# A change to a kernel

A Trainium2 kernel in Tile for eight cores. Each change is traced through the code before it is run; then its result is given, and at the end why.

## The inputs

From the reference program:

~~~python
kernel_name = 'mk_adaln_d1_jaxref_r8_b4ba29'
~~~

The reference program's inputs, by name, type and shape, before any split over the cores:

~~~text
L0_attn_u: bfloat16 [1, 2048, 128]
L0_attn_log_A: bfloat16 [128]
L0_attn_W_B: bfloat16 [128, 128]
L0_attn_b_B: bfloat16 [128]
L0_attn_W_C: bfloat16 [128, 128]
L0_attn_b_C: bfloat16 [128]
L0_attn_W_D: bfloat16 [128, 128]
L0_attn_b_D: bfloat16 [128]
L0_attn_log_dt: bfloat16 [1]
L0_ffn_router_w: bfloat16 [160, 128]
L0_ffn_expert_bias: bfloat16 [160]
L0_ffn_w_gate: bfloat16 [160, 64, 128]
L0_ffn_w_down: bfloat16 [160, 128, 64]
L0_ffn_w_gate_shared: bfloat16 [64, 128]
L0_ffn_w_down_shared: bfloat16 [128, 64]
L0_c: bfloat16 [1, 128]
L0_wmod: bfloat16 [128, 768]
~~~

## The kernel

This version passes the check below.

~~~python
import numpy as np
import concourse.bass as bass
from concourse import mybir
BF = mybir.dt.bfloat16
F32 = mybir.dt.float32
AF = mybir.ActivationFunctionType
ALU = mybir.AluOpType
RG = [list(range(8))]
EPS = 1e-5
SHARD = ("core_a", "core_b", "hbm")
def input_shard_spec():
    return {"L0_attn_u": (None, SHARD, None), "L0_ffn_w_gate": (None, SHARD, None)}
def bc(ap, n):
    return ap.unsqueeze(1).broadcast_to([ap.shape[0], n, ap.shape[1]])
def carry_table():
    t = np.zeros((8, 16), np.float32)
    for c in range(8):
        for j in range(8):
            t[c, j] = 256 * max(c - 1 - j, 0)
            t[c, 8 + j] = 1.0 if j < c else 0.0
    return np.ascontiguousarray(np.broadcast_to(t[:, None, :], (8, 128, 16))).reshape(8 * 128, 16)
def kernel(tc, ins, outs):
    nc = tc.nc
    table = nc.inline_tensor(carry_table(), name="carry_table")
    with (
        tc.sbuf_pool(name="w", bufs=1) as w,
        tc.sbuf_pool(name="hp", bufs=7) as hp,
        tc.psum_pool(name="ap", bufs=1) as accp,
        tc.manual_schedule(),
    ):
        body(tc, nc, ins, outs[0], table, w, hp, accp)
def body(tc, nc, ins, out, table, w, hp, accp):
    V, S, T, G, D = nc.vector, nc.scalar, nc.tensor, nc.gpsimd, nc.sync
    WG, WD = ins["L0_ffn_w_gate"], ins["L0_ffn_w_down"]
    al = w.tile([128, 8, 1], F32, name="al")
    wgT = [w.tile([128, 8, 2, 128], BF, name="wgT%d" % k) for k in range(4)]
    rem = w.tile([128, 8, 4, 128], BF, name="rem")
    S.preload_act_table_set("natural_log_exp_and_others")
    pid = S.partition_id()
    x = w.tile([128, 2, 128], BF, name="x")
    D.dma_start(out=x[:], in_=ins["L0_attn_u"][0].rearrange("(p j) d -> p j d", j=2))
    cols = w.tile([128, 5], BF, name="cols")
    D.dma_start(out=cols[:, 0:1], in_=ins["L0_c"][0:1, :].rearrange("a d -> d a"))
    wmod = w.tile([128, 768], BF, name="wmod")
    D.dma_start(out=wmod[:], in_=ins["L0_wmod"][:, :])
    wB = w.tile([128, 128], BF, name="wB")
    D.dma_start(out=wB[:], in_=ins["L0_attn_W_B"][:, :])
    wC = w.tile([128, 128], BF, name="wC")
    D.dma_start(out=wC[:], in_=ins["L0_attn_W_C"][:, :])
    wD = w.tile([128, 128], BF, name="wD")
    D.dma_start(out=wD[:], in_=ins["L0_attn_W_D"][:, :])
    wgl = w.tile([128, 10, 128], BF, name="wgl")
    D.dma_start(out=wgl[:, 0:8, :], in_=WG[0:128])
    wd = w.tile([128, 128, 64], BF, name="wd")
    cuts = [5 * q for q in range(8)] + [40 + 8 * q for q in range(12)]
    for a, b in zip(cuts, cuts[1:]):
        D.dma_start(out=wd[:, a:b, :], in_=WD[0:128, a:b, :])
    D.dma_start(out=wgl[:, 8:10, :], in_=WG[128:160].rearrange("e (g s) h -> (e g) s h", s=2))
    ctab = w.tile([128, 16], F32, name="ctab")
    S.dma_start(out=ctab[:], in_=table[bass.ds(pid * 128, 128), :])
    rows = w.tile([1, 320], BF, name="rows")
    identf = w.tile([128, 128], F32, name="identf")
    G.memset(identf[:], 0.0)
    G.affine_select(out=identf[:], in_=identf[:], compare_op=ALU.not_equal, fill=1.0, base=0,
                    pattern=[[-1, 128]], channel_multiplier=1)
    G.dma_start(out=cols[:, 2:3], in_=ins["L0_attn_log_A"][:].unsqueeze(1))
    G.dma_start(out=cols[:, 1:2], in_=ins["L0_attn_log_dt"][:].unsqueeze(0).broadcast_to([128, 1]))
    G.dma_start(out=rows[0:1, 0:128], in_=ins["L0_attn_b_B"][:].unsqueeze(0))
    G.dma_start(out=rows[0:1, 160:320], in_=ins["L0_ffn_expert_bias"][:].unsqueeze(0))
    G.dma_start(out=cols[:, 3:4], in_=ins["L0_attn_b_C"][:].unsqueeze(1))
    G.dma_start(out=cols[:, 4:5], in_=ins["L0_attn_b_D"][:].unsqueeze(1))
    iota = w.tile([128, 256], F32, name="iota")
    G.iota(iota[:], pattern=[[1, 256]], base=1, channel_multiplier=0, allow_small_or_imprecise_dtypes=True)
    rw = w.tile([80, 2, 128], BF, name="rw")
    G.dma_start(out=rw[:], in_=ins["L0_ffn_router_w"][:, :].rearrange("(p j) h -> p j h", j=2))
    wgs = w.tile([64, 128], BF, name="wgs")
    G.dma_start(out=wgs[:], in_=ins["L0_ffn_w_gate_shared"][:, :])
    wds = w.tile([128, 64], BF, name="wds")
    G.dma_start(out=wds[:], in_=ins["L0_ffn_w_down_shared"][:, :])
    onesb = w.tile([128, 256], BF, name="onesb")
    V.memset(onesb[:], 1.0)
    eps = w.tile([128, 1], F32, name="eps")
    V.memset(eps[:], EPS)
    onesf = w.tile([128, 128], F32, name="onesf")
    V.memset(onesf[:], 1.0)
    identb = w.tile([128, 128], BF, name="identb")
    V.tensor_copy(out=identb[:], in_=identf[:])
    y = [accp.tile([128, 128], F32, tag="AB"[j], name="y%d" % j) for j in range(2)]
    def stats(src, tag):
        st = w.tile([128, 2, 6], F32, name="st" + tag)
        mv = w.tile([128, 2, 2], F32, name="mv" + tag)
        for j in range(2):
            V.bn_stats(out=st[:, j, :], in_=src[j])
        for j in range(2):
            V.bn_aggr(out=mv[:, j, :], in_=st[:, j, :])
        rs = w.tile([128, 2], F32, name="rs" + tag)
        S.activation(rs[:], mv[:, :, 1], AF.Ln, bias=eps[:])
        S.activation(rs[:], rs[:], AF.Exp, scale=-0.5)
        return mv, rs
    def normalize(src, dst, mv, rs, tag):
        nm = w.tile([128, 1], F32, name="nm" + tag)
        V.scalar_tensor_tensor(out=nm[:], in0=mv[:, 1, 0:1], scalar=-1.0, in1=rs[:, 1:2], op0=ALU.mult, op1=ALU.mult)
        S.activation(dst[1][:], src[1], AF.Identity, bias=nm[:], scale=rs[:, 1:2])
        V.tensor_scalar(out=dst[0][:], in0=src[0], scalar1=mv[:, 0, 0:1], scalar2=rs[:, 0:1],
                        op0=ALU.subtract, op1=ALU.mult)
    early = tc.collective(replica_groups=RG, shared_outs=[al[:], rem[:]] + [t[:] for t in wgT], sems=6)
    cc = early.__enter__()
    with tc.psum_pool(name="pp", bufs=1) as pp:
        warm = pp.tile([128, 128], F32, tag="p5", name="warm")
        def keep_warm(n):
            for _ in range(n):
                T.matmul(warm[:], lhsT=onesb[:, 0:128], rhs=onesb[:, 0:128], start=True, stop=True)
        keep_warm(27)
        silf = w.tile([128, 1], F32, name="silf")
        S.activation(silf[:], cols[:, 0:1], AF.Exp, scale=-1.0)
        mv1, rs1 = stats([x[:, 0, :], x[:, 1, :]], "1")
        V.tensor_scalar(out=silf[:], in0=silf[:], scalar1=1.0, scalar2=None, op0=ALU.add)
        V.reciprocal(out=silf[:], in_=silf[:])
        sil = w.tile([128, 2], BF, name="sil")
        V.tensor_tensor(out=sil[:, 0:1], in0=silf[:], in1=cols[:, 0:1], op=ALU.mult)
        V.scalar_tensor_tensor(out=sil[:, 1:2], in0=silf[:], scalar=cols[:, 0:1], in1=sil[:, 0:1],
                               op0=ALU.mult, op1=ALU.subtract)
        xn = [w.tile([128, 128], F32, name="xn%d" % j) for j in range(2)]
        normalize([x[:, 0, :], x[:, 1, :]], xn, mv1, rs1, "1")
        modp = pp.tile([128, 6, 2], F32, tag="p0", name="modp")
        for k in range(6):
            T.matmul(modp[:, k, :], lhsT=wmod[:, k * 128:(k + 1) * 128], rhs=sil[:], start=True, stop=True)
        mod = w.tile([128, 6], F32, name="mod")
        V.tensor_reduce(out=mod[:], in_=modp[:], axis=mybir.AxisListType.X, op=ALU.add)
        sa, ca, ga, sb, cb, gb = (mod[:, k:k + 1] for k in range(6))
        V.tensor_scalar(out=mod[:, 1::3], in0=mod[:, 1::3], scalar1=1.0, scalar2=None, op0=ALU.add)
        wbt = pp.tile([128, 128], BF, tag="p1", name="wbt")
        T.transpose(wbt[:], wB[:], identb[:])
        wBT = w.tile([128, 128], BF, name="wBT")
        S.copy(out=wBT[:], in_=wbt[:])
        tx = []
        for j in range(2):
            tx.append(pp.tile([128, 128], F32, tag="p%d" % (2 + j), name="tx"))
            T.transpose(tx[j][:], xn[j][:], identf[:])
        dtA = w.tile([128, 2], F32, name="dtA")
        S.activation(dtA[:], cols[:, 1:3], AF.Exp)
        hT = w.tile([128, 256], BF, name="hT")
        V.tensor_scalar(out=hT[:, 0::2], in0=tx[0][:], scalar1=ca, scalar2=sa, op0=ALU.mult, op1=ALU.add)
        S.activation(hT[:, 1::2], tx[1][:], AF.Identity, bias=sa, scale=ca)
        nega = w.tile([128, 1], F32, name="nega")
        V.scalar_tensor_tensor(out=nega[:], in0=dtA[:, 0:1], scalar=-1.0, in1=dtA[:, 1:2], op0=ALU.mult, op1=ALU.mult)
        abar = w.tile([128, 1], F32, name="abar")
        S.activation(abar[:], nega[:], AF.Exp)
        keep_warm(2)
        bu = pp.tile([128, 256], F32, tag="p4", name="bu")
        T.matmul(bu[:], lhsT=rows[0:1, 0:128], rhs=onesb[0:1, :], start=True, stop=False)
        T.matmul(bu[:], lhsT=wBT[:], rhs=hT[:], start=False, stop=True)
        sg = w.tile([128, 2], F32, name="sg")
        gab = mod[:, 2::3]
        V.tensor_scalar(out=sg[:], in0=gab, scalar1=0.0, scalar2=2.0, op0=ALU.is_ge, op1=ALU.mult)
        V.scalar_tensor_tensor(out=gab, in0=gab, scalar=-1.0, in1=gab, op0=ALU.mult, op1=ALU.max)
        V.tensor_scalar(out=gab, in0=gab, scalar1=0.25, scalar2=None, op0=ALU.max)
        V.scalar_tensor_tensor(out=gab, in0=sg[:], scalar=-1.0, in1=gab, op0=ALU.add, op1=ALU.mult)
        bsum = w.tile([128, 1], F32, name="bsum")
        G.tensor_tensor(out=bsum[:], in0=cols[:, 3:4], in1=cols[:, 4:5], op=ALU.add)
        diag = w.tile([128, 128], F32, name="diag")
        G.tensor_scalar(out=diag[:], in0=identf[:], scalar1=bsum[:], scalar2=ga, op0=ALU.mult, op1=ALU.mult)
        xs = w.tile([128, 256], F32, name="xs")
        V.tensor_tensor_scan(out=xs[:], data0=abar[:].broadcast_to([128, 256]), data1=bu[:], initial=0.0,
                             op0=ALU.mult, op1=ALU.add)
        inc = cc.remote_dma_broadcast_einops(al[:], xs[:, 255:256], remote_sem=cc.sems[0], repeat="R p f -> S p R f")
        wT = w.tile([128, 8, 128], BF, name="wT")
        rT = w.tile([128, 4, 128], BF, name="rT")
        def flip(tag, k0):
            tp = pp.tile([128, 4, 128], BF, tag=tag, name="tp")
            for k in range(4):
                T.transpose(tp[:, k, :], wgl[:, k0 + k, :], identb[:])
            S.copy(out=wT[:, k0:k0 + 4, :], in_=tp[:])
        def send(k):
            return cc.remote_dma_broadcast_einops(
                wgT[k][:].rearrange("p r s e -> p r (s e)"), wT[:, 2 * k:2 * k + 2, :].rearrange("p s e -> p (s e)"),
                remote_sem=cc.sems[1 + k], repeat="R p f -> S p R f")
        wCs = w.tile([128, 128], F32, name="wCs")
        V.tensor_scalar(out=wCs[:], in0=wC[:], scalar1=ga, scalar2=dtA[:, 0:1], op0=ALU.mult, op1=ALU.mult)
        wDs = w.tile([128, 128], BF, name="wDs")
        V.tensor_scalar(out=wDs[:], in0=wD[:], scalar1=ga, scalar2=None, op0=ALU.mult)
        apow = w.tile([128, 256], F32, name="apow")
        coef = w.tile([128, 8], F32, name="coef")
        S.activation(apow[:], iota[:], AF.Exp, scale=nega[:])
        S.activation(coef[:], ctab[:, 0:8], AF.Exp, scale=nega[:])
        V.tensor_tensor(out=coef[:], in0=coef[:], in1=ctab[:, 8:16], op=ALU.mult)
        for j in range(2):
            T.matmul(y[j][:], lhsT=identb[:], rhs=x[:, j, :], start=True, stop=False)
        flip("p0", 0)
        flip("p4", 4)
        incs = [send(0), send(1)]
        tcf = pp.tile([128, 128], F32, tag="p2", name="tcf")
        T.transpose(tcf[:], wCs[:], identf[:])
        tdb = pp.tile([128, 128], BF, tag="p3", name="tdb")
        T.transpose(tdb[:], wDs[:], identb[:])
        wCT = w.tile([128, 128], F32, name="wCT")
        V.tensor_copy(out=wCT[:], in_=tcf[:])
        wDT = w.tile([128, 128], BF, name="wDT")
        V.tensor_copy(out=wDT[:], in_=tdb[:])
        for j in range(2):
            T.matmul(y[j][:], lhsT=onesf[:], rhs=diag[:], start=False, stop=False)
        for j in range(2):
            T.matmul(y[j][:], lhsT=xs[:, j::2], rhs=wCT[:], start=False, stop=False)
            T.matmul(y[j][:], lhsT=hT[:, j::2], rhs=wDT[:], start=False, stop=False)
        gbi = w.tile([128, 1], F32, name="gbi")
        V.reciprocal(out=gbi[:], in_=gb)
        dgs = w.tile([128, 2, 128], F32, name="dgs")
        G.tensor_scalar(out=dgs[:, 0, :], in0=identf[:], scalar1=gb, scalar2=None, op0=ALU.mult)
        G.tensor_scalar(out=dgs[:, 1, :], in0=identf[:], scalar1=gbi[:], scalar2=None, op0=ALU.mult)
        cc.wait_inc(cc.sems[0], inc, acquire=[al[:]])
        carry = w.tile([128, 1], F32, name="carry")
        cj = w.tile([128, 8], F32, name="cj")
        V.scalar_tensor_tensor(out=cj[:], in0=al[:, :, 0], scalar=1.0, in1=coef[:], op0=ALU.mult, op1=ALU.mult,
                               accum_out=carry[:])
        wcc = w.tile([128, 128], F32, name="wcc")
        V.tensor_scalar(out=wcc[:], in0=wCT[:], scalar1=carry[:], scalar2=None, op0=ALU.mult)
        for j in range(2):
            T.matmul(y[j][:], lhsT=apow[:, j::2], rhs=wcc[:], start=False, stop=True)
        ts = pp.tile([128, 512], BF, tag="p1", name="ts")
        for j in range(2):
            T.transpose(ts[:, 192 + 80 * j:272 + 80 * j], rw[:, j, :], identb[0:80, 0:80])
        T.transpose(ts[:, 0:64], wgs[:], identb[0:64, 0:64])
        T.transpose(ts[0:64, 64:192], wds[:], identb[:])
        wgsT = w.tile([128, 64], BF, name="wgsT")
        S.copy(out=wgsT[:], in_=ts[:, 0:64])
        wdsT = w.tile([64, 128], BF, name="wdsT")
        S.copy(out=wdsT[:], in_=ts[0:64, 64:192])
        mv2, rs2 = stats([y[0][:], y[1][:]], "2")
        gbp = pp.tile([128, 2, 128], F32, tag="p0", name="gbp")
        T.matmul(gbp[:].rearrange("p a b -> p (a b)"), lhsT=onesf[:], rhs=dgs[:].rearrange("p a b -> p (a b)"),
                 start=True, stop=True)
        keep_warm(8)
        rwT = w.tile([128, 160], F32, name="rwT")
        V.tensor_copy(out=rwT[:].rearrange("h (p j) -> h j p", j=2), in_=ts[:, 192:352].rearrange("h (j p) -> h j p", j=2))
        xn2 = [w.tile([128, 128], F32, name="xn2%d" % j) for j in range(2)]
        normalize([y[0][:], y[1][:]], xn2, mv2, rs2, "2")
        S.preload_act_table_set("sigmoid_and_others")
        h2f = w.tile([128, 256], F32, name="h2f")
        tx2 = []
        for j in range(2):
            tx2.append(pp.tile([128, 128], F32, tag="p%d" % (2 + j), name="tx2"))
            T.transpose(tx2[j][:], xn2[j][:], identf[:])
        for j in range(2):
            V.tensor_scalar(out=h2f[:, j * 128:(j + 1) * 128], in0=tx2[j][:], scalar1=cb, scalar2=sb,
                            op0=ALU.mult, op1=ALU.add)
        h2 = w.tile([128, 256], BF, name="h2")
        V.tensor_copy(out=h2[:], in_=h2f[:])
        lg = pp.tile([128, 2, 160], F32, tag="p5", name="lg")
        T.matmul(lg[:], lhsT=onesb[0:1, 0:128], rhs=bc(rows[0:1, 160:320], 2), start=True, stop=False)
        for j in range(2):
            T.matmul(lg[:, j, :], lhsT=h2f[:, j * 128:(j + 1) * 128], rhs=rwT[:], start=False, stop=(j == 1))
        pr = w.tile([128, 2, 160], F32, name="pr")
        S.activation(pr[:], lg[:], AF.Sigmoid)
        S.preload_act_table_set("silu_and_others")
        gbr = w.tile([128, 2, 128], F32, name="gbr")
        x1g = w.tile([128, 2, 128], F32, name="x1g")
        V.tensor_copy(out=gbr[:], in_=gbp[:])
        for j in range(2):
            V.tensor_tensor(out=x1g[:, j, :], in0=y[j][:], in1=gbr[:, 1, :], op=ALU.mult)
        for k in range(2):
            cc.wait_inc(cc.sems[1 + k], incs[k], acquire=[wgT[k][:]])
    with tc.psum_pool(name="zp", bufs=3, reuse_waits="tile") as zp:
        xa = w.tile([128, 8, 2, 128], BF, name="xa")
        groups = []
        for k in range(3):
            for q in range(4):
                tiles = [(wgT[k][:, r, s, :], wd[:, :, 8 * r + 2 * k + s]) for r in (2 * q, 2 * q + 1) for s in range(2)]
                groups.append((tiles, 0, 2, 0))
        for j in range(2):
            for q in range(2):
                tiles = [(wgT[3][:, r, s, :], wd[:, :, 8 * r + 6 + s]) for r in range(4 * q, 4 * q + 4) for s in range(2)]
                groups.append((tiles, j, j + 1, 0))
            for q in range(2):
                tiles = [(rem[:, r, s, :], rem[:, r, 2 + s, :]) for r in range(4 * q, 4 * q + 4) for s in range(2)]
                groups.append((tiles, j, j + 1, 1))
        n = len(groups)
        h1s, hws = {}, {}
        facc = {}
        cT = w.tile([128, 2, 256], BF, name="cT")
        def up(g):
            tiles, a, b, m = groups[g]
            z = zp.tile([128, 1024], F32, tag="z", name="z")
            wdt = 128 * (b - a)
            for k, (lhsT, _) in enumerate(tiles):
                T.matmul(z[:, k * wdt:(k + 1) * wdt], lhsT=lhsT, rhs=h2[:, a * 128:b * 128], start=True, stop=True)
            h1s[g] = hp.tile([128, 1024], BF, name="h1")
            S.activation(h1s[g][:], z[:], AF.Silu)
        def gate(g):
            tiles, a, b, m = groups[g]
            hws[g] = hp.tile([128, 1024], BF, name="hw")
            shape = "p (k t) -> p k t"
            V.tensor_tensor(out=hws[g][:].rearrange(shape, k=len(tiles)), in0=h1s[g][:].rearrange(shape, k=len(tiles)),
                            in1=bc(cT[:, m, a * 128:b * 128], len(tiles)), op=ALU.mult)
        def down(g):
            tiles, a, b, m = groups[g]
            for k, (_, rhs) in enumerate(tiles):
                for j in range(a, b):
                    c0 = (k * (b - a) + j - a) * 128
                    last = k == len(tiles) - 1 and g == (15 if j == 0 else 19)
                    T.matmul(facc[j][:], lhsT=hws[g][:, c0:c0 + 128], rhs=rhs, start=False, stop=last)
        zs = zp.tile([64, 256], F32, tag="z", name="zs")
        T.matmul(zs[:], lhsT=wgsT[:], rhs=h2[:], start=True, stop=True)
        hs = w.tile([64, 256], BF, name="hs")
        S.activation(hs[:], zs[:], AF.Silu)
        facc[0] = accp.tile([128, 128], F32, tag="A", name="facc0")
        T.matmul(facc[0][:], lhsT=identf[:], rhs=x1g[:, 0, :], start=True, stop=False)
        up(0)
        wdrl = w.tile([128, 32, 8], BF, name="wdrl")
        S.dma_start(out=wdrl[:], in_=WD[128:160, :, bass.ds(pid * 8, 8)].rearrange("e h i -> h e i"))
        up(1)
        up(2)
        T.matmul(facc[0][:], lhsT=hs[:, 0:128], rhs=wdsT[:], start=False, stop=False)
        mx = w.tile([128, 2, 8], F32, name="mx")
        zap = w.tile([128, 2, 160], F32, name="zap")
        for j in range(2):
            V.max(out=mx[:, j, :], in_=pr[:, j, :])
        for j in range(2):
            V.match_replace(out=zap[:, j, :], in_to_replace=mx[:, j, :], in_values=pr[:, j, :], imm_value=0.0)
        ssum = w.tile([128, 2], F32, name="ssum")
        V.tensor_reduce(out=ssum[:], in_=mx[:], axis=mybir.AxisListType.X, op=ALU.add)
        V.tensor_scalar(out=ssum[:], in0=ssum[:], scalar1=1e-9, scalar2=0.4, op0=ALU.add, op1=ALU.mult)
        tw = w.tile([128, 2, 160], F32, name="tw")
        V.tensor_tensor(out=tw[:, :, 0:128], in0=pr[:, :, 0:128], in1=zap[:, :, 0:128], op=ALU.subtract)
        G.tensor_tensor(out=tw[:, :, 128:160], in0=pr[:, :, 128:160], in1=zap[:, :, 128:160], op=ALU.subtract)
        V.reciprocal(out=ssum[:], in_=ssum[:])
        cx = w.tile([128, 2, 128], BF, name="cx")
        cxr = w.tile([128, 2, 32, 4], BF, name="cxr")
        ctp = accp.tile([128, 2, 128], BF, tag="B", name="ctp")
        for j in range(2):
            V.tensor_scalar(out=cx[:, j, :], in0=tw[:, j, 0:128], scalar1=ssum[:, j:j + 1], scalar2=None, op0=ALU.mult)
            T.transpose(ctp[:, j, :], cx[:, j, :], identb[:])
        V.tensor_copy(out=cT[:, 0, :], in_=ctp[:].rearrange("e j p -> e (j p)"))
        for j in range(2):
            G.tensor_scalar(out=cxr[:, j], in0=tw[:, j, 128:160].unsqueeze(2).broadcast_to([128, 32, 4]),
                            scalar1=ssum[:, j:j + 1], scalar2=None, op0=ALU.mult)
        incs += [send(2), send(3)]
        wdrp = w.tile([128, 2, 32, 4], BF, name="wdrp")
        G.tensor_copy(out=wdrp[:], in_=wdrl[:].rearrange("h e (g s) -> h s e g", s=2))
        facc[1] = accp.tile([128, 128], F32, tag="B", name="facc1")
        up(3)
        T.matmul(facc[1][:], lhsT=identf[:], rhs=x1g[:, 1, :], start=True, stop=False)
        T.matmul(facc[1][:], lhsT=hs[:, 128:256], rhs=wdsT[:], start=False, stop=False)
        ob = [w.tile([128, 128], BF, name="ob%d" % j) for j in range(2)]
        def finish(j):
            V.tensor_tensor(out=ob[j][:], in0=facc[j][:], in1=gbr[:, 0, :], op=ALU.mult)
            return cx2.remote_dma_broadcast_einops(xa[:, :, j, :], ob[j][:], remote_sem=cx2.sems[j], repeat="R p f -> S p R f")
        for g in range(n):
            if g == 4:
                tp2 = zp.tile([128, 4, 128], BF, tag="z", name="tp2")
                for k in range(2):
                    T.transpose(tp2[:, k, :], wgl[:, 8 + k, :], identb[:])
                for k in range(2):
                    T.transpose(tp2[:, 2 + k, :], wdrp[:, k, :, :].rearrange("h e g -> h (e g)"), identb[:])
                V.tensor_copy(out=rT[:], in_=tp2[:])
                incr = cc.remote_dma_broadcast_einops(
                    rem[:].rearrange("p r s e -> p r (s e)"), rT[:].rearrange("p s e -> p (s e)"), remote_sem=cc.sems[5],
                    repeat="R p f -> S p R f")
                for k in (2, 3):
                    cc.wait_inc(cc.sems[1 + k], incs[k], acquire=[wgT[k][:]])
                cc.wait_inc(cc.sems[5], incr, acquire=[rem[:]])
                early.__exit__(None, None, None)
            if g + 4 < n:
                up(g + 4)
            gate(g)
            if g == 8:
                ctr = zp.tile([128, 2, 128], BF, tag="z", name="ctr")
                for j in range(2):
                    T.transpose(ctr[:, j, :], cxr[:, j].rearrange("t e g -> t (e g)"), identb[:])
                V.tensor_copy(out=cT[:, 1, :], in_=ctr[:].rearrange("e j p -> e (j p)"))
            down(g)
            if g == 16:
                late = tc.collective(replica_groups=RG, shared_outs=[xa[:]], sems=2)
                cx2 = late.__enter__()
            if g == 17:
                inc2 = [finish(0)]
        inc2.append(finish(1))
        for j in range(2):
            cx2.wait_inc(cx2.sems[j], inc2[j], acquire=[xa[:, :, j, :]])
        late.__exit__(None, None, None)
        D.dma_start(out=out[0].rearrange("(r p j) d -> p r (j d)", r=8, p=128), in_=xa[:].rearrange("p r j d -> p r (j d)"))
~~~

## The check

Each version is built for the chip and then run in the instruction-level simulator with its race detector on. The run must end, and the outputs must be finite and agree with the reference within bounds. A version can fail by a data race, a semaphore race, a deadlock, NaN or inf, wrong values, a read of memory that it has not written, or a refusal by the build. The simulator fills memory that was never written with NaN and refuses most reads of bytes that still belong to an earlier tile. Tile gives a tile its slot at its first write; tiles of one tag take their slots in the order in which the code first writes them, while other ready work may be reordered; a deadlock over slots is found when the kernel is built.

## Change 1, to the kernel above

~~~diff
--- before.py
+++ after.py
@@ -52,10 +52,10 @@
     wgl = w.tile([128, 10, 128], BF, name="wgl")
     D.dma_start(out=wgl[:, 0:8, :], in_=WG[0:128])
     wd = w.tile([128, 128, 64], BF, name="wd")
-    cuts = [5 * q for q in range(8)] + [40 + 8 * q for q in range(12)]
-    for a, b in zip(cuts, cuts[1:]):
-        D.dma_start(out=wd[:, a:b, :], in_=WD[0:128, a:b, :])
-    D.dma_start(out=wgl[:, 8:10, :], in_=WG[128:160].rearrange("e (g s) h -> (e g) s h", s=2))
+    def load_wd(a, b):
+        for q in range(a, b):
+            D.dma_start(out=wd[:, 8 * q:8 * q + 8, :], in_=WD[0:128, 8 * q:8 * q + 8, :])
+    load_wd(0, 5)
     ctab = w.tile([128, 16], F32, name="ctab")
     S.dma_start(out=ctab[:], in_=table[bass.ds(pid * 128, 128), :])
     rows = w.tile([1, 320], BF, name="rows")
@@ -69,8 +69,9 @@
     G.dma_start(out=rows[0:1, 160:320], in_=ins["L0_ffn_expert_bias"][:].unsqueeze(0))
     G.dma_start(out=cols[:, 3:4], in_=ins["L0_attn_b_C"][:].unsqueeze(1))
     G.dma_start(out=cols[:, 4:5], in_=ins["L0_attn_b_D"][:].unsqueeze(1))
-    iota = w.tile([128, 256], F32, name="iota")
-    G.iota(iota[:], pattern=[[1, 256]], base=1, channel_multiplier=0, allow_small_or_imprecise_dtypes=True)
+    ramp = w.tile([128, 2, 256], F32, name="ramp")
+    G.iota(ramp[:, 1, :], pattern=[[-1, 256]], base=255, channel_multiplier=0, allow_small_or_imprecise_dtypes=True)
+    G.iota(ramp[:, 0, :], pattern=[[1, 256]], base=1, channel_multiplier=0, allow_small_or_imprecise_dtypes=True)
     rw = w.tile([80, 2, 128], BF, name="rw")
     G.dma_start(out=rw[:], in_=ins["L0_ffn_router_w"][:, :].rearrange("(p j) h -> p j h", j=2))
     wgs = w.tile([64, 128], BF, name="wgs")
@@ -140,10 +141,12 @@
         dtA = w.tile([128, 2], F32, name="dtA")
         S.activation(dtA[:], cols[:, 1:3], AF.Exp)
         hT = w.tile([128, 256], BF, name="hT")
+        nega = w.tile([128, 1], F32, name="nega")
+        V.scalar_tensor_tensor(out=nega[:], in0=dtA[:, 0:1], scalar=-1.0, in1=dtA[:, 1:2], op0=ALU.mult, op1=ALU.mult)
         V.tensor_scalar(out=hT[:, 0::2], in0=tx[0][:], scalar1=ca, scalar2=sa, op0=ALU.mult, op1=ALU.add)
         S.activation(hT[:, 1::2], tx[1][:], AF.Identity, bias=sa, scale=ca)
-        nega = w.tile([128, 1], F32, name="nega")
-        V.scalar_tensor_tensor(out=nega[:], in0=dtA[:, 0:1], scalar=-1.0, in1=dtA[:, 1:2], op0=ALU.mult, op1=ALU.mult)
+        apow = w.tile([128, 2, 256], F32, name="apow")
+        S.activation(apow[:, 1, :], ramp[:, 1, :], AF.Exp, scale=nega[:])
         abar = w.tile([128, 1], F32, name="abar")
         S.activation(abar[:], nega[:], AF.Exp)
         keep_warm(2)
@@ -161,9 +164,15 @@
         diag = w.tile([128, 128], F32, name="diag")
         G.tensor_scalar(out=diag[:], in0=identf[:], scalar1=bsum[:], scalar2=ga, op0=ALU.mult, op1=ALU.mult)
         xs = w.tile([128, 256], F32, name="xs")
+        last = w.tile([128, 1], F32, name="last")
+        V.scalar_tensor_tensor(out=xs[:], in0=bu[:], scalar=1.0, in1=apow[:, 1, :], op0=ALU.mult, op1=ALU.mult,
+                               accum_out=last[:])
+        inc = cc.remote_dma_broadcast_einops(al[:], last[:], remote_sem=cc.sems[0], repeat="R p f -> S p R f")
         V.tensor_tensor_scan(out=xs[:], data0=abar[:].broadcast_to([128, 256]), data1=bu[:], initial=0.0,
                              op0=ALU.mult, op1=ALU.add)
-        inc = cc.remote_dma_broadcast_einops(al[:], xs[:, 255:256], remote_sem=cc.sems[0], repeat="R p f -> S p R f")
+        gbv = w.tile([128, 2], F32, name="gbv")
+        V.reciprocal(out=gbv[:, 1:2], in_=gb)
+        V.tensor_copy(out=gbv[:, 0:1], in_=gb)
         wT = w.tile([128, 8, 128], BF, name="wT")
         rT = w.tile([128, 4, 128], BF, name="rT")
         def flip(tag, k0):
@@ -175,20 +184,17 @@
             return cc.remote_dma_broadcast_einops(
                 wgT[k][:].rearrange("p r s e -> p r (s e)"), wT[:, 2 * k:2 * k + 2, :].rearrange("p s e -> p (s e)"),
                 remote_sem=cc.sems[1 + k], repeat="R p f -> S p R f")
+        gd = w.tile([128, 1], F32, name="gd")
+        G.tensor_tensor(out=gd[:], in0=ga, in1=dtA[:, 0:1], op=ALU.mult)
         wCs = w.tile([128, 128], F32, name="wCs")
-        V.tensor_scalar(out=wCs[:], in0=wC[:], scalar1=ga, scalar2=dtA[:, 0:1], op0=ALU.mult, op1=ALU.mult)
+        S.activation(wCs[:], wC[:], AF.Copy, scale=gd[:])
         wDs = w.tile([128, 128], BF, name="wDs")
-        V.tensor_scalar(out=wDs[:], in0=wD[:], scalar1=ga, scalar2=None, op0=ALU.mult)
-        apow = w.tile([128, 256], F32, name="apow")
+        S.activation(wDs[:], wD[:], AF.Copy, scale=ga)
+        S.activation(apow[:, 0, :], ramp[:, 0, :], AF.Exp, scale=nega[:])
         coef = w.tile([128, 8], F32, name="coef")
-        S.activation(apow[:], iota[:], AF.Exp, scale=nega[:])
         S.activation(coef[:], ctab[:, 0:8], AF.Exp, scale=nega[:])
-        V.tensor_tensor(out=coef[:], in0=coef[:], in1=ctab[:, 8:16], op=ALU.mult)
         for j in range(2):
             T.matmul(y[j][:], lhsT=identb[:], rhs=x[:, j, :], start=True, stop=False)
-        flip("p0", 0)
-        flip("p4", 4)
-        incs = [send(0), send(1)]
         tcf = pp.tile([128, 128], F32, tag="p2", name="tcf")
         T.transpose(tcf[:], wCs[:], identf[:])
         tdb = pp.tile([128, 128], BF, tag="p3", name="tdb")
@@ -197,16 +203,21 @@
         V.tensor_copy(out=wCT[:], in_=tcf[:])
         wDT = w.tile([128, 128], BF, name="wDT")
         V.tensor_copy(out=wDT[:], in_=tdb[:])
+        V.tensor_tensor(out=coef[:], in0=coef[:], in1=ctab[:, 8:16], op=ALU.mult)
+        flip("p0", 0)
         for j in range(2):
             T.matmul(y[j][:], lhsT=onesf[:], rhs=diag[:], start=False, stop=False)
         for j in range(2):
             T.matmul(y[j][:], lhsT=xs[:, j::2], rhs=wCT[:], start=False, stop=False)
             T.matmul(y[j][:], lhsT=hT[:, j::2], rhs=wDT[:], start=False, stop=False)
-        gbi = w.tile([128, 1], F32, name="gbi")
-        V.reciprocal(out=gbi[:], in_=gb)
-        dgs = w.tile([128, 2, 128], F32, name="dgs")
-        G.tensor_scalar(out=dgs[:, 0, :], in0=identf[:], scalar1=gb, scalar2=None, op0=ALU.mult)
-        G.tensor_scalar(out=dgs[:, 1, :], in0=identf[:], scalar1=gbi[:], scalar2=None, op0=ALU.mult)
+        incs = [send(0)]
+        gbd = nc.dram_tensor("gbd", [2, 128], F32)
+        gbr = w.tile([128, 2, 128], F32, name="gbr")
+        G.dma_start(out=gbd[:, :].rearrange("a p -> p a"), in_=gbv[:])
+        G.dma_start(out=gbr[:], in_=gbd[:, :].unsqueeze(0).broadcast_to([128, 2, 128]))
+        G.memset(wd[0:1, 40:41, 0:1], 0.0)
+        load_wd(5, 16)
+        D.dma_start(out=wgl[:, 8:10, :], in_=WG[128:160].rearrange("e (g s) h -> (e g) s h", s=2))
         cc.wait_inc(cc.sems[0], inc, acquire=[al[:]])
         carry = w.tile([128, 1], F32, name="carry")
         cj = w.tile([128, 8], F32, name="cj")
@@ -215,67 +226,71 @@
         wcc = w.tile([128, 128], F32, name="wcc")
         V.tensor_scalar(out=wcc[:], in0=wCT[:], scalar1=carry[:], scalar2=None, op0=ALU.mult)
         for j in range(2):
-            T.matmul(y[j][:], lhsT=apow[:, j::2], rhs=wcc[:], start=False, stop=True)
+            T.matmul(y[j][:], lhsT=apow[:, 0, j::2], rhs=wcc[:], start=False, stop=True)
+        flip("p4", 4)
         ts = pp.tile([128, 512], BF, tag="p1", name="ts")
         for j in range(2):
             T.transpose(ts[:, 192 + 80 * j:272 + 80 * j], rw[:, j, :], identb[0:80, 0:80])
         T.transpose(ts[:, 0:64], wgs[:], identb[0:64, 0:64])
         T.transpose(ts[0:64, 64:192], wds[:], identb[:])
+        mv2, rs2 = stats([y[0][:], y[1][:]], "2")
+        keep_warm(14)
+        rwT = w.tile([128, 160], F32, name="rwT")
+        V.tensor_copy(out=rwT[:].rearrange("h (p j) -> h j p", j=2), in_=ts[:, 192:352].rearrange("h (j p) -> h j p", j=2))
+        xn2 = [w.tile([128, 128], F32, name="xn2%d" % j) for j in range(2)]
+        normalize([y[0][:], y[1][:]], xn2, mv2, rs2, "2")
         wgsT = w.tile([128, 64], BF, name="wgsT")
         S.copy(out=wgsT[:], in_=ts[:, 0:64])
         wdsT = w.tile([64, 128], BF, name="wdsT")
         S.copy(out=wdsT[:], in_=ts[0:64, 64:192])
-        mv2, rs2 = stats([y[0][:], y[1][:]], "2")
-        gbp = pp.tile([128, 2, 128], F32, tag="p0", name="gbp")
-        T.matmul(gbp[:].rearrange("p a b -> p (a b)"), lhsT=onesf[:], rhs=dgs[:].rearrange("p a b -> p (a b)"),
-                 start=True, stop=True)
-        keep_warm(8)
-        rwT = w.tile([128, 160], F32, name="rwT")
-        V.tensor_copy(out=rwT[:].rearrange("h (p j) -> h j p", j=2), in_=ts[:, 192:352].rearrange("h (j p) -> h j p", j=2))
-        xn2 = [w.tile([128, 128], F32, name="xn2%d" % j) for j in range(2)]
-        normalize([y[0][:], y[1][:]], xn2, mv2, rs2, "2")
         S.preload_act_table_set("sigmoid_and_others")
         h2f = w.tile([128, 256], F32, name="h2f")
+        h2 = w.tile([128, 256], BF, name="h2")
+        lg = pp.tile([128, 2, 160], F32, tag="p4", name="lg")
+        pr = w.tile([128, 2, 160], F32, name="pr")
+        x1 = w.tile([128, 2, 128], F32, name="x1")
+        T.matmul(lg[:], lhsT=onesb[0:1, 0:128], rhs=bc(rows[0:1, 160:320], 2), start=True, stop=False)
         tx2 = []
         for j in range(2):
-            tx2.append(pp.tile([128, 128], F32, tag="p%d" % (2 + j), name="tx2"))
+            tx2.append(pp.tile([128, 128], F32, tag="p%d" % (2 * j), name="tx2"))
             T.transpose(tx2[j][:], xn2[j][:], identf[:])
         for j in range(2):
             V.tensor_scalar(out=h2f[:, j * 128:(j + 1) * 128], in0=tx2[j][:], scalar1=cb, scalar2=sb,
                             op0=ALU.mult, op1=ALU.add)
-        h2 = w.tile([128, 256], BF, name="h2")
+        for j in range(2):
+            T.matmul(lg[:, j, :], lhsT=h2f[:, j * 128:(j + 1) * 128], rhs=rwT[:], start=False, stop=(j == 1))
         V.tensor_copy(out=h2[:], in_=h2f[:])
-        lg = pp.tile([128, 2, 160], F32, tag="p5", name="lg")
-        T.matmul(lg[:], lhsT=onesb[0:1, 0:128], rhs=bc(rows[0:1, 160:320], 2), start=True, stop=False)
-        for j in range(2):
-            T.matmul(lg[:, j, :], lhsT=h2f[:, j * 128:(j + 1) * 128], rhs=rwT[:], start=False, stop=(j == 1))
-        pr = w.tile([128, 2, 160], F32, name="pr")
         S.activation(pr[:], lg[:], AF.Sigmoid)
         S.preload_act_table_set("silu_and_others")
-        gbr = w.tile([128, 2, 128], F32, name="gbr")
+        wdrl = w.tile([128, 32, 8], BF, name="wdrl")
+        S.dma_start(out=wdrl[:], in_=WD[128:160, :, bass.ds(pid * 8, 8)].rearrange("e h i -> h e i"))
+        for j in range(2):
+            V.tensor_copy(out=x1[:, j, :], in_=y[j][:])
         x1g = w.tile([128, 2, 128], F32, name="x1g")
-        V.tensor_copy(out=gbr[:], in_=gbp[:])
-        for j in range(2):
-            V.tensor_tensor(out=x1g[:, j, :], in0=y[j][:], in1=gbr[:, 1, :], op=ALU.mult)
-        for k in range(2):
-            cc.wait_inc(cc.sems[1 + k], incs[k], acquire=[wgT[k][:]])
+        xhi = w.tile([128, 2, 128], BF, name="xhi")
+        xlo = w.tile([128, 2, 128], BF, name="xlo")
+        G.tensor_tensor(out=x1g[:], in0=x1[:], in1=bc(gbr[:, 1, :], 2), op=ALU.mult)
+        incs += [send(1)]
+        cc.wait_inc(cc.sems[1], incs[0], acquire=[wgT[0][:]])
     with tc.psum_pool(name="zp", bufs=3, reuse_waits="tile") as zp:
         xa = w.tile([128, 8, 2, 128], BF, name="xa")
         groups = []
-        for k in range(3):
-            for q in range(4):
-                tiles = [(wgT[k][:, r, s, :], wd[:, :, 8 * r + 2 * k + s]) for r in (2 * q, 2 * q + 1) for s in range(2)]
-                groups.append((tiles, 0, 2, 0))
-        for j in range(2):
-            for q in range(2):
-                tiles = [(wgT[3][:, r, s, :], wd[:, :, 8 * r + 6 + s]) for r in range(4 * q, 4 * q + 4) for s in range(2)]
-                groups.append((tiles, j, j + 1, 0))
-            for q in range(2):
-                tiles = [(rem[:, r, s, :], rem[:, r, 2 + s, :]) for r in range(4 * q, 4 * q + 4) for s in range(2)]
-                groups.append((tiles, j, j + 1, 1))
+        def add(tiles, a, b, m):
+            size = 8 // (b - a)
+            groups.extend((tiles[q:q + size], a, b, m) for q in range(0, len(tiles), size))
+        def main(k):
+            return [(wgT[k][:, r, s, :], wd[:, :, 8 * r + 2 * k + s]) for r in range(8) for s in range(2)]
+        rest = [(rem[:, r, s, :], rem[:, r, 2 + s, :]) for r in range(8) for s in range(2)]
+        for k in range(2):
+            for j in range(2):
+                add(main(k), j, j + 1, 0)
+        add(main(2), 0, 2, 0)
+        for j in range(2):
+            add(main(3), j, j + 1, 0)
+            add(rest, j, j + 1, 1)
         n = len(groups)
         h1s, hws = {}, {}
-        facc = {}
+        facc, begun = {}, set()
         cT = w.tile([128, 2, 256], BF, name="cT")
         def up(g):
             tiles, a, b, m = groups[g]
@@ -284,67 +299,82 @@
             for k, (lhsT, _) in enumerate(tiles):
                 T.matmul(z[:, k * wdt:(k + 1) * wdt], lhsT=lhsT, rhs=h2[:, a * 128:b * 128], start=True, stop=True)
             h1s[g] = hp.tile([128, 1024], BF, name="h1")
-            S.activation(h1s[g][:], z[:], AF.Silu)
+            for c in halves(g):
+                S.activation(h1s[g][:, c], z[:, c], AF.Silu)
+        def halves(g):
+            return [slice(0, 512), slice(512, 1024)] if g == 0 else [slice(0, 1024)]
         def gate(g):
             tiles, a, b, m = groups[g]
             hws[g] = hp.tile([128, 1024], BF, name="hw")
-            shape = "p (k t) -> p k t"
-            V.tensor_tensor(out=hws[g][:].rearrange(shape, k=len(tiles)), in0=h1s[g][:].rearrange(shape, k=len(tiles)),
-                            in1=bc(cT[:, m, a * 128:b * 128], len(tiles)), op=ALU.mult)
+            for c in halves(g):
+                k = len(tiles) // len(halves(g))
+                V.tensor_tensor(out=hws[g][:, c].rearrange("p (k t) -> p k t", k=k),
+                                in0=h1s[g][:, c].rearrange("p (k t) -> p k t", k=k),
+                                in1=bc(cT[:, m, a * 128:b * 128], k), op=ALU.mult)
+        def add_to(j, lhsT, rhs, stop=False):
+            T.matmul(facc[j][:], lhsT=lhsT, rhs=rhs, start=j not in begun, stop=stop)
+            begun.add(j)
         def down(g):
             tiles, a, b, m = groups[g]
             for k, (_, rhs) in enumerate(tiles):
                 for j in range(a, b):
                     c0 = (k * (b - a) + j - a) * 128
                     last = k == len(tiles) - 1 and g == (15 if j == 0 else 19)
-                    T.matmul(facc[j][:], lhsT=hws[g][:, c0:c0 + 128], rhs=rhs, start=False, stop=last)
-        zs = zp.tile([64, 256], F32, tag="z", name="zs")
-        T.matmul(zs[:], lhsT=wgsT[:], rhs=h2[:], start=True, stop=True)
-        hs = w.tile([64, 256], BF, name="hs")
-        S.activation(hs[:], zs[:], AF.Silu)
-        facc[0] = accp.tile([128, 128], F32, tag="A", name="facc0")
-        T.matmul(facc[0][:], lhsT=identf[:], rhs=x1g[:, 0, :], start=True, stop=False)
-        up(0)
-        wdrl = w.tile([128, 32, 8], BF, name="wdrl")
-        S.dma_start(out=wdrl[:], in_=WD[128:160, :, bass.ds(pid * 8, 8)].rearrange("e h i -> h e i"))
-        up(1)
-        up(2)
-        T.matmul(facc[0][:], lhsT=hs[:, 0:128], rhs=wdsT[:], start=False, stop=False)
+                    add_to(j, hws[g][:, c0:c0 + 128], rhs, last)
+        for g in range(3):
+            up(g)
         mx = w.tile([128, 2, 8], F32, name="mx")
         zap = w.tile([128, 2, 160], F32, name="zap")
+        tw = w.tile([128, 2, 160], F32, name="tw")
+        ssum = w.tile([128, 2], F32, name="ssum")
+        cx = w.tile([128, 2, 128], BF, name="cx")
+        ctp = accp.tile([128, 2, 128], BF, tag="A", name="ctp")
         for j in range(2):
             V.max(out=mx[:, j, :], in_=pr[:, j, :])
-        for j in range(2):
+            V.tensor_reduce(out=ssum[:, j:j + 1], in_=mx[:, j, :], axis=mybir.AxisListType.X, op=ALU.add)
             V.match_replace(out=zap[:, j, :], in_to_replace=mx[:, j, :], in_values=pr[:, j, :], imm_value=0.0)
-        ssum = w.tile([128, 2], F32, name="ssum")
-        V.tensor_reduce(out=ssum[:], in_=mx[:], axis=mybir.AxisListType.X, op=ALU.add)
-        V.tensor_scalar(out=ssum[:], in0=ssum[:], scalar1=1e-9, scalar2=0.4, op0=ALU.add, op1=ALU.mult)
-        tw = w.tile([128, 2, 160], F32, name="tw")
-        V.tensor_tensor(out=tw[:, :, 0:128], in0=pr[:, :, 0:128], in1=zap[:, :, 0:128], op=ALU.subtract)
-        G.tensor_tensor(out=tw[:, :, 128:160], in0=pr[:, :, 128:160], in1=zap[:, :, 128:160], op=ALU.subtract)
-        V.reciprocal(out=ssum[:], in_=ssum[:])
-        cx = w.tile([128, 2, 128], BF, name="cx")
-        cxr = w.tile([128, 2, 32, 4], BF, name="cxr")
-        ctp = accp.tile([128, 2, 128], BF, tag="B", name="ctp")
-        for j in range(2):
+            V.tensor_scalar(out=ssum[:, j:j + 1], in0=ssum[:, j:j + 1], scalar1=1e-9, scalar2=0.4, op0=ALU.add, op1=ALU.mult)
+            V.tensor_tensor(out=tw[:, j, 0:128], in0=pr[:, j, 0:128], in1=zap[:, j, 0:128], op=ALU.subtract)
+            V.reciprocal(out=ssum[:, j:j + 1], in_=ssum[:, j:j + 1])
             V.tensor_scalar(out=cx[:, j, :], in0=tw[:, j, 0:128], scalar1=ssum[:, j:j + 1], scalar2=None, op0=ALU.mult)
             T.transpose(ctp[:, j, :], cx[:, j, :], identb[:])
-        V.tensor_copy(out=cT[:, 0, :], in_=ctp[:].rearrange("e j p -> e (j p)"))
+            V.tensor_copy(out=cT[:, 0, j * 128:(j + 1) * 128], in_=ctp[:, j, :])
+            if j == 0:
+                up(3)
+                gate(0)
+        cxr = w.tile([128, 2, 32, 4], BF, name="cxr")
+        G.tensor_tensor(out=tw[:, :, 128:160], in0=pr[:, :, 128:160], in1=zap[:, :, 128:160], op=ALU.subtract)
         for j in range(2):
             G.tensor_scalar(out=cxr[:, j], in0=tw[:, j, 128:160].unsqueeze(2).broadcast_to([128, 32, 4]),
                             scalar1=ssum[:, j:j + 1], scalar2=None, op0=ALU.mult)
         incs += [send(2), send(3)]
         wdrp = w.tile([128, 2, 32, 4], BF, name="wdrp")
         G.tensor_copy(out=wdrp[:], in_=wdrl[:].rearrange("h e (g s) -> h s e g", s=2))
-        facc[1] = accp.tile([128, 128], F32, tag="B", name="facc1")
-        up(3)
-        T.matmul(facc[1][:], lhsT=identf[:], rhs=x1g[:, 1, :], start=True, stop=False)
-        T.matmul(facc[1][:], lhsT=hs[:, 128:256], rhs=wdsT[:], start=False, stop=False)
+        G.tensor_copy(out=xhi[:], in_=x1g[:])
+        G.tensor_tensor(out=xlo[:], in0=x1g[:], in1=xhi[:], op=ALU.subtract)
+        facc[0] = accp.tile([128, 128], F32, tag="B", name="facc0")
+        facc[1] = accp.tile([128, 128], F32, tag="A", name="facc1")
+        cc.wait_inc(cc.sems[2], incs[1], acquire=[wgT[1][:]])
+        hs = w.tile([64, 256], BF, name="hs")
         ob = [w.tile([128, 128], BF, name="ob%d" % j) for j in range(2)]
         def finish(j):
             V.tensor_tensor(out=ob[j][:], in0=facc[j][:], in1=gbr[:, 0, :], op=ALU.mult)
             return cx2.remote_dma_broadcast_einops(xa[:, :, j, :], ob[j][:], remote_sem=cx2.sems[j], repeat="R p f -> S p R f")
         for g in range(n):
+            if g == 4:
+                for k in (2, 3):
+                    cc.wait_inc(cc.sems[1 + k], incs[k], acquire=[wgT[k][:]])
+            if g == 5:
+                cc.wait_inc(cc.sems[5], incr, acquire=[rem[:]])
+                early.__exit__(None, None, None)
+            if g + 4 < n:
+                up(g + 4)
+            if g:
+                gate(g)
+            if g == 2:
+                zs = zp.tile([64, 256], F32, tag="z", name="zs")
+                T.matmul(zs[:], lhsT=wgsT[:], rhs=h2[:], start=True, stop=True)
+                S.activation(hs[:], zs[:], AF.Silu)
             if g == 4:
                 tp2 = zp.tile([128, 4, 128], BF, tag="z", name="tp2")
                 for k in range(2):
@@ -355,19 +385,17 @@
                 incr = cc.remote_dma_broadcast_einops(
                     rem[:].rearrange("p r s e -> p r (s e)"), rT[:].rearrange("p s e -> p (s e)"), remote_sem=cc.sems[5],
                     repeat="R p f -> S p R f")
-                for k in (2, 3):
-                    cc.wait_inc(cc.sems[1 + k], incs[k], acquire=[wgT[k][:]])
-                cc.wait_inc(cc.sems[5], incr, acquire=[rem[:]])
-                early.__exit__(None, None, None)
-            if g + 4 < n:
-                up(g + 4)
-            gate(g)
-            if g == 8:
+            if g == 7:
                 ctr = zp.tile([128, 2, 128], BF, tag="z", name="ctr")
                 for j in range(2):
                     T.transpose(ctr[:, j, :], cxr[:, j].rearrange("t e g -> t (e g)"), identb[:])
                 V.tensor_copy(out=cT[:, 1, :], in_=ctr[:].rearrange("e j p -> e (j p)"))
             down(g)
+            if g == 6:
+                for j in range(2):
+                    add_to(j, hs[:, j * 128:(j + 1) * 128], wdsT[:])
+                    add_to(j, identb[:], xhi[:, j, :])
+                    add_to(j, identb[:], xlo[:, j, :])
             if g == 16:
                 late = tc.collective(replica_groups=RG, shared_outs=[xa[:]], sems=2)
                 cx2 = late.__enter__()
~~~

### Trace

1. The diff in order:
 - `wd` loads become `load_wd(0, 5)`, then `load_wd(5, 16)` and the `wgl[:, 8:10]` load behind a one-element `G.memset`.
 - `iota` becomes `ramp` [128,2,256]; `apow` gains a reversed row.
 - `last` [128,1] replaces `xs[:, 255:256]` as broadcast source.
 - `gbv` and DRAM `gbd` replace `gbi`, `dgs`, `gbp`; `gbr` is now loaded from `gbd`.
 - `wCs`/`wDs` move to the scalar engine, with `gd`.
 - `flip("p4", 4)` and `send(1)` move later; `lg` goes to p4, `tx2` to p0/p2.
 - `x1`, `xhi`, `xlo` are new. Groups are rebuilt; `ctp` goes to tag A, `facc[0]` to B, `facc[1]` to A. `halves`, `add_to` and `begun` are new. `zs`, `ctr`, the waits and `early.__exit__` move.

2. Do the loads still cover `wd`? `load_wd(0, 5)` writes rows 0..39 and `load_wd(5, 16)` writes 40..127 (last slice 120:128). The memset touches partition 0, row 40, column 0; the DMA for q=5 rewrites that element. It is a write-after-write on one tile, so the load waits for it, and the later loads queue behind on the sync engine. Zero does not survive.

3. Is `last` the same number as scan element 255? `ramp[:, 1, i]` = 255 - i, so `apow[:, 1, i]` = exp(nega·(255-i)) = abar^(255-i). The sum of bu[i]·abar^(255-i) is the scan's final value. `nega` is now emitted before `apow[:, 1, :]`, which reads it. The form `scalar_tensor_tensor(... op1=ALU.mult, accum_out=...)` is used for `carry` as a plain sum in the printed code. Only `bu` is in PSUM among the two tensor inputs. `xs` is then overwritten by the scan on the same engine, and nobody reads the first contents; the broadcast reads `last`, not `xs`. `down` has its own local `last`, so the name does not leak.

4. `gd` = ga·dtA[:, 0:1], from SBUF on GpSimd, after the vector clamp on `gab` (tile dependency). `wCs` = wC·gd equals the old two-factor product. `AF.Copy` with a per-partition scale: the Trainium skill, on ScalarE activation LUTs, lets scale be a pointer operand and puts copy in every table set. `apow[:, 0, :]` is written before the matmul on `apow[:, 0, j::2]`. `coef` is multiplied by the mask before the `cj` read.

5. `gbr` through DRAM. `gbv[:, 0:1]` = gb and `gbv[:, 1:2]` = 1/gb, both after the clamp. The store puts gbv[p, a] at gbd[a, p]; the load gives gbr[q, a, t] = gbv[t, a]. That equals the old ones-times-diagonal product: gb along columns in row 0, its reciprocal in row 1. Question: is the load ordered behind the store? Both are GpSimd DMAs, and the Trainium skill's DMA page says the same queue does not order a read behind a write; a completion wait is needed. So everything rests on a generated semaphore for `gbd`. It is one named handle, accessed whole by both DMAs, and tracing sees both accesses; but it comes from `nc.dram_tensor`, not from a pool. No printed line shows it being left out of tracking, nor a line that proves it tracked. This stays the main residual risk, with the 4-byte strided destination second (slow, but not shown illegal).

6. PSUM tags in `pp`. p0: modp, tp, tx2[0]. p2: tx[0], tcf, tx2[1]. p3: tx[1], tdb. p4: bu, tp, lg. p1: wbt, ts. p5: warm. Each later tile's first write follows its predecessor's reader: `S.copy` of tp precedes lg and tx2[0]; `V.tensor_copy(out=wCT...)` precedes tx2[1]. The queues form no cycle: the scalar copy of the p4 `tp` needs only its transposes, and normalization needs vector stats. Does `lg` survive the intervening transposes? They go to other banks, so its bits hold; its bias matmul sets all 320 columns.

7. Accumulator tags. A: y0, ctp, facc1. B: y1, facc0. y's last readers are the `x1` copies, ahead of the router chain. ctp transpose 0 is read by the vector copy, then gate(0), then cx[:, 1] is made; transpose 1 needs cx[:, 1], so the tensor engine cannot write that bank during copy 0. facc1 is first written in down(2), after copy 1. Banks: six for pp or zp (3 × 4 KiB), plus two: eight.

8. Groups: size 8 for one half, 4 for both. k=0 gives 0,1 (j=0) and 2,3 (j=1); k=1 gives 4..7; k=2 gives 8..11; then 12,13 main and 14,15 rest for j=0, 16..19 for j=1. n=20, so the constants 15, 19, 16 and 17 still match. gate(0) is called inside router pass j=0; it reads columns 0:128 of cT[:, 0], just written. up(3) comes before the loop and the loop begins with up(4), so no group is skipped or doubled; `if g:` avoids a second gate(0).

9. Semaphores. `incs` is appended in order 0, 1, 2, 3. Sem 1 is waited with incs[0] before up(0); sem 2 with incs[1] before up(4), the first wgT[1] use. At g=4 sems 3 and 4 are waited before up(8), the first wgT[2] use. `incr` is made later in g=4 and waited at g=5; rem is first used by up(14) at g=10. No send depends on a later wait. send(2), send(3) read wT[4:8], filled by the p4 flip.

10. Slots. zp has three: at g=2 up(6) then zs, at g=4 up(8) then tp2, at g=7 up(11) then ctr. Each is released by a silu or vector copy behind already issued work. h1 has at most five live of seven. ctr fills cT[:, 1] before gate(14). No circular wait appears.

11. Accumulation. `start=j not in begun` gives one start per bank: down(0) for j=0, down(2) for j=1. At g=6 hs, xhi and xlo are added; hs was written at g=2, xhi and xlo before the loop. hi plus lo keeps roughly 16 bits of x1g, well above bf16 output. Does GpSimd touch PSUM for x1g? No, the vector engine copies y to `x1` first. The halved silu and gate(0) split at 512 columns, four tiles each, so the reshape fits.

12. Weighing: values, semaphores and slots all close. The riskiest access is the read of `gbd` by `G.dma_start(out=gbr[:], ...)`; its ordering relies on the dependency traced from the preceding `gbd` store. If that were absent, a data race would be first. The forecast is a pass.

Verdict before the run: it passes the check (chance of passing: 71 in 100).

### Result

The version passed the check.

## Why change 1 passed

A near version failed with a data race:

~~~text
concourse.bass_interp.WorkerRaceCondition: Worker process crashed during simulation: 1 (exit code 1), 2 (exit code 1), 3 (exit code 1), 4 (exit code 1), 5 (exit code 1), 6 (exit code 1), 7 (exit code 1), 8 (exit code 1)
Worker 1 raised bass_rust.RaceCondition: Multi-core race on wgT2_108: prior op issued by core 0, current op issued by core 0 (detected on core 0)
READ(wgT2_108) without proper synchronization with prior op WRITE(wgT2_108) that updates collective_3_88 to 2, but this READ only waited on collective_3_88 >= 0.
[cut]
~~~

From that version to this one:

~~~diff
--- before.py
+++ after.py
@@ -362,7 +362,8 @@
             return cx2.remote_dma_broadcast_einops(xa[:, :, j, :], ob[j][:], remote_sem=cx2.sems[j], repeat="R p f -> S p R f")
         for g in range(n):
-            if g == 5:
+            if g == 4:
                 for k in (2, 3):
                     cc.wait_inc(cc.sems[1 + k], incs[k], acquire=[wgT[k][:]])
+            if g == 5:
                 cc.wait_inc(cc.sems[5], incr, acquire=[rem[:]])
                 early.__exit__(None, None, None)
~~~

The place most easily broken is the first read of `wgT[2]`, whose bytes arrive from the cores' pushes. `cc.wait_inc` in its default form executes nothing by itself; it declares the count, and of the accesses of the `acquire=` buffers only those that come later in the code wait for it. So the declaration must precede the first reader.

The groups put `main(2)` at 8 to 11, and `up(g + 4)` runs four groups ahead, so `up(8)` is emitted in trip g = 4. Here `if g == 4:` declares the counts for k = 2 and 3 before `up(g + 4)` in that same trip, and the matmuls on `wgT[2]` wait.

The near version declared them at g == 5, one trip after `up(8)`. Its message fits: a read of `wgT2_108` against a write that updates `collective_3_88`, where "this READ only waited on collective_3_88 >= 0". The message names only the buffer, but the code leaves one reader, a matmul of `up(8)`: of groups 8 to 11, which read `wgT[2]`, only `up(8)` is emitted before the declaration at g == 5. `rem` is first read by `up(14)` at g = 10, so its declaration at g == 5 is early enough. The deciding rule comes from the settled behaviour of `wait_inc` and agrees with the message.

On a chip. No chip run of this version is shown, and a pass in the simulator leaves that open.

The trace in hindsight. The forecast was right. Step 9 decided it: "At g=4 sems 3 and 4 are waited before up(8)" is the line that separates the two versions. Step 8's count of 20 groups, with `main(2)` at 8 to 11, supports it.

Step 12 misplaced the risk: "The riskiest access is the read of `gbd`". The near run shows `wgT[2]` one trip from a race.

Step 9's "No send depends on a later wait" was stated without looking at what `wait_inc` executes; it holds, since here every `cc.wait_inc` stands later in the code than the sends that it counts, and only later accesses wait for it.

Step 5 left the tracking of `gbd` open on no printed line; the pass settles that doubt for the simulator only.

To carry over. When a lookahead or group order changes, find the trip that first emits a read of each remotely written buffer, and check that its `cc.wait_inc` with that buffer in `acquire=` stands earlier in the code.
